# A change to a kernel

A Trainium2 kernel in Tile for eight cores. Each change is traced through the code before it is run; then its result is given, and at the end why.

## The inputs

From the reference program:

~~~python
kernel_name = 'mk_adaln_ffn_d1_seqx_r8_f404a4'
~~~

The reference program's inputs, by name, type and shape, before any split over the cores:

~~~text
x: bfloat16 [128, 32, 512]
cond_128: bfloat16 [128, 128]
fside_S_0: bfloat16 [32]
L0_cond_weight: bfloat16 [32, 8, 9]
L0_cond_c_weight: bfloat16 [32, 128]
L0_ffn_w_gate: bfloat16 [1376, 512]
L0_ffn_w_up: bfloat16 [1376, 512]
L0_ffn_w_down: bfloat16 [512, 1376]
~~~

## The kernel

This version passes the check below.

~~~python
import concourse.bass as bass
import concourse.tile as tile
from concourse import mybir
from concourse.libnrt import PhysicalAddress, get_dma_mask_from_physical
from concourse.replica_groups import logical_to_physical_core_id
BF = mybir.dt.bfloat16
F16 = mybir.dt.float16
F32 = mybir.dt.float32
ALU = mybir.AluOpType
ACTF = mybir.ActivationFunctionType
ET = mybir.EngineType
X = mybir.AxisListType.X
MAGIC = 1536.0
NT = 4
PB = 1280
BLOCKED = (1, 2)
H = 512
INTER = 1376
PADI = 1408
CH = 43
CW = 8 * CH
KT = 11
KA = 6
CORES = ("core_a", "core_b", "hbm")
def input_shard_spec():
    return {
        "x": (CORES, None, None),
        "cond_128": (CORES, None),
        "L0_ffn_w_gate": (CORES, None),
        "L0_ffn_w_up": (CORES, None),
        "L0_ffn_w_down": (CORES, None),
    }
WAVES = [(t, lo, lo + 256) for t in range(3) for lo in (0, 256)]
QUADS = [(t, cb, hb) for t in (3,) for cb in range(2) for hb in range(2)]
NW = 2 + 2 * 4 + len(QUADS)
def kernel(tc, ins, outs):
    nc = tc.nc
    x, cond, fside = ins["x"], ins["cond_128"], ins["fside_S_0"]
    cw, ccw = ins["L0_cond_weight"], ins["L0_cond_c_weight"]
    wg, wu, wd = ins["L0_ffn_w_gate"], ins["L0_ffn_w_up"], ins["L0_ffn_w_down"]
    V, S, P, T = nc.vector, nc.scalar, nc.gpsimd, nc.tensor
    ov = outs[0][:, :, :].rearrange("(r t j) c l -> t (j c) r l", r=8, t=NT)
    with (
        tc.sbuf_pool(name="sb", bufs=1) as sb,
        tc.sbuf_pool(name="work", bufs=2) as wk,
        tc.psum_pool(name="ps", bufs=2) as ps,
    ):
        wl = [sb.tile([128, 8, 2 * 4 * CH], BF, name=f"wl{c}") for c in range(4)]
        wdl = sb.tile([128, 8, 12 * 64], BF, name="wdl")
        rx = [sb.tile([128, 8, hi - lo], BF, name=f"rx{i}") for i, (_, lo, hi) in enumerate(WAVES)]
        rt = [sb.tile([128, 8, 256], BF, name=f"rt{t}{cb}") for t in (3,) for cb in range(2)]
        rq = [rt[cb][64 * hb : 64 * hb + 64] for t, cb, hb in QUADS]
        oq = [sb.tile([128, 128], BF, name=f"oq{t}{cb}{hb}") for t, cb, hb in QUADS]
        with (
            tc.collective(
                replica_groups=[list(range(8))],
                shared_outs=[*[w[:] for w in wl], wdl[:], *[r[:] for r in rx], *[r[:] for r in rt]],
                sems=4 + NW,
            ) as cc,
            tc.manual_schedule(engines={ET.PE, ET.DVE, ET.Activation, ET.SP, ET.Pool}),
        ):
            wraw = sb.tile([86, 4, H], BF, name="wraw")
            x3 = sb.tile([96, 16, 520], BF, name="x3")
            wdraw = sb.tile([64, INTER], BF, name="wdraw")
            xt = sb.tile([128, 3, H], BF, name="xt")
            xg = sb.tile([128, 2, 2, 128], BF, name="xg")
            cwr = sb.tile([32, 8, 9], BF, name="cwr")
            condr = sb.tile([16, 128], BF, name="condr")
            ccr = sb.tile([32, 128], BF, name="ccr")
            biasw = sb.tile([128, 32], BF, name="biasw")
            def load_w(eng, w, a, gu):
                eng.dma_start(wraw[:, 2 * gu + a, :], w[86 * a : 86 * a + 86, :])
            def load_x(eng, t, n0, n1):
                eng.dma_start(
                    x3[32 * t : 32 * t + 32, n0:n1, 4 - t : 516 - t],
                    x[n0:n1, :, :].rearrange("n c l -> c n l"),
                )
            idf = sb.tile([128, 128], F32, name="idf")
            gmask = sb.tile([32, 4], F32, name="gmask")
            dummy = sb.tile([128, 1], F32, name="dummy")
            ones = sb.tile([128, 4], BF, name="ones")
            idb = sb.tile([128, 128], BF, name="idb")
            idh = sb.tile([128, 128], F16, name="idh")
            zer = sb.tile([128, H], BF, name="zer")
            load_w(nc.sync, wg, 0, 0)
            load_w(nc.sync, wu, 0, 1)
            nc.sync.dma_start(cwr[:], cw[:, :, :])
            V.memset(zer[:], 0.0)
            for t in range(3):
                rows = slice(32 * t, 32 * t + 32)
                V.memset(x3[rows, :, 0 : 4 - t], 0.0)
                V.memset(x3[rows, :, 516 - t : 520], 0.0)
            V.memset(dummy[:], 0.0)
            V.memset(biasw[:], 0.0)
            V.memset(ones[:], 1.0)
            load_x(nc.sync, 0, 0, 4)
            load_x(nc.sync, 1, 0, 4)
            load_x(nc.sync, 2, 0, 4)
            for n0, n1 in ((4, 8), (8, 12), (12, 16)):
                for t in range(3):
                    load_x(nc.sync, t, n0, n1)
            S.activation(dummy[:], dummy[:], ACTF.Silu)
            P.memset(gmask[:], 1.0)
            P.memset(idf[:], 0.0)
            P.affine_select(
                out=gmask[:], in_=gmask[:], compare_op=ALU.is_ge, fill=0.0, base=0,
                pattern=[[-8, 4]], channel_multiplier=1,
            )
            P.affine_select(
                out=idf[:], in_=idf[:], compare_op=ALU.not_equal, fill=1.0, base=0,
                pattern=[[-1, 128]], channel_multiplier=1,
            )
            P.affine_select(
                out=gmask[:], in_=gmask[:], compare_op=ALU.is_ge, fill=0.0, base=7,
                pattern=[[8, 4]], channel_multiplier=-1,
            )
            nc.gpsimd.dma_start(condr[:], cond[:, :])
            nc.gpsimd.dma_start(ccr[:], ccw[:, :])
            nc.gpsimd.dma_start(biasw[0:1, :], fside[:].rearrange("(a c) -> a c", a=1))
            V.tensor_copy(idb[:], idf[:])
            V.tensor_copy(idh[:], idf[:])
            wam = sb.tile([86, 2, 2], F32, name="wam")
            wsc = sb.tile([86, 2, 2], F32, name="wsc")
            winv = sb.tile([86, 2, 2], F32, name="winv")
            wq16 = sb.tile([86, 4, H], F16, name="wq16")
            wq = sb.tile([86, 4, H], BF, name="wq")
            mine = sb.tile([128, 4, 2, 4, CH], BF, name="mine")
            def w_max(p, gu, eng=V):
                eng.tensor_reduce(
                    wam[:, p, gu : gu + 1], wraw[:, 2 * gu + p, :], axis=X, op=ALU.max, apply_absolute_value=True
                )
            def w_scale(p):
                V.tensor_scalar(wsc[:, p, :], wam[:, p, :], 1.0 / 127.0, 1e-8, op0=ALU.mult, op1=ALU.max)
                V.reciprocal(winv[:, p, :], wsc[:, p, :])
            def w_round(p, gu, eng):
                a = 2 * gu + p
                if eng is S:
                    S.activation(wq16[:, a, :], wraw[:, a, :], ACTF.Copy, bias=MAGIC, scale=winv[:, p, gu : gu + 1])
                else:
                    eng.tensor_scalar(
                        wq16[:, a, :], wraw[:, a, :], winv[:, p, gu : gu + 1], MAGIC, op0=ALU.mult, op1=ALU.add
                    )
            def w_dequant(p, gu, eng):
                a = 2 * gu + p
                eng.tensor_scalar(
                    wq[:, a, :], wq16[:, a, :], -MAGIC, wsc[:, p, gu : gu + 1], op0=ALU.add, op1=ALU.mult
                )
            pws = {}
            def w_transpose(p, gu):
                a = 2 * gu + p
                pw = ps.tile([128, 4, 86], BF, tag="tp", name="pw")
                for k in range(4):
                    T.transpose(pw[:, k, :], wq[:, a, 128 * k : 128 * k + 128], idb[0:86, 0:86])
                pws[p, gu] = pw
            def w_evac(p, gu, hf, copy):
                copy(mine[:, 2 * p + hf, gu, :, :], pws[p, gu][:, :, CH * hf : CH * hf + CH])
            def w_evac2(p, gu, copy):
                src = pws[p, gu][:].rearrange("p k (hf j) -> p hf k j", hf=2)
                copy(mine[:, 2 * p : 2 * p + 2, gu, :, :], src)
            def w_send(*cs):
                for c in cs:
                    cc.remote_dma_broadcast_einops(
                        wl[c][:], mine[:, c].rearrange("p g k j -> p (g k j)"),
                        remote_sem=cc.sems[c], local_sem=cc.sems[6], repeat="R p f -> S p R f",
                    )
                    cc.wait_inc(cc.sems[c], 16, acquire=[wl[c][:]])
            def w_send0(gu):
                cols = slice(4 * CH * gu, 4 * CH * gu + 4 * CH)
                cc.remote_dma_broadcast_einops(
                    wl[0][:, :, cols], mine[:, 0, gu].rearrange("p k j -> p (k j)"),
                    remote_sem=cc.sems[7 * gu], local_sem=cc.sems[6], repeat="R p f -> S p R f",
                )
                cc.wait_inc(cc.sems[7 * gu], 16, acquire=[wl[0][:, :, cols]])
            def keep_warm(n):
                warm = ps.tile([128, H], F32, tag="u", name="warm")
                for _ in range(n):
                    T.matmul(warm[:], zer[:, 0:128], zer[:], start=True, stop=True)
            w3 = sb.tile([96, 3, 32], BF, name="w3")
            wexp = sb.tile([32, 9, 4, 8], BF, name="wexp")
            ctT = sb.tile([128, 48], BF, name="ctT")
            ctx = sb.tile([128, NT], F32, name="ctx")
            p3s = []
            def conv_weights():
                V.tensor_tensor(
                    wexp[:],
                    cwr[:].rearrange("o c t -> o t c").unsqueeze(2).broadcast_to([32, 9, 4, 8]),
                    gmask[:].unsqueeze(1).unsqueeze(3).broadcast_to([32, 9, 4, 8]),
                    op=ALU.mult,
                )
                p3 = ps.tile([96, 3, 32], BF, tag="dn", name="p3")
                for m in range(3):
                    T.transpose(
                        p3[:, m, :], wexp[:, 3 * m : 3 * m + 3].rearrange("o t g c -> o (t g c)"), idb[0:32, 0:32]
                    )
                S.copy(w3[:], p3[:])
            pcs = []
            def context_t():
                pc = ps.tile([128, 48], BF, tag="tp", name="pc")
                T.transpose(pc[:, 0:16], condr[:], idb[0:16, 0:16])
                T.transpose(pc[:, 16:48], ccr[:], idb[0:32, 0:32])
                pcs.append(pc)
            def context_evac():
                S.copy(ctT[:], pcs[0][:])
            def context():
                pctx = ps.tile([128, NT], F32, tag="u", name="pctx")
                cview = ctT[:, 0:16].rearrange("d (t j) -> d j t", j=4)
                for j in range(4):
                    T.matmul(pctx[32 * j : 32 * j + 32, :], ctT[:, 16:48], cview[:, j, :], start=True, stop=False)
                    T.matmul(pctx[32 * j : 32 * j + 32, :], biasw[:], ones[:], start=False, stop=True)
                S.copy(ctx[:], pctx[:])
            xam = sb.tile([128, NT], F32, name="xam")
            sx = sb.tile([128, NT], F32, name="sx")
            epsx = sb.tile([128, NT], F32, name="epsx")
            xinv = sb.tile([128, NT], F32, name="xinv")
            xqT = [sb.tile([128, 4, 128], BF, name=f"xqT{t}") for t in range(NT)]
            xq = [sb.tile([128, H], F16, name=f"xq{t}") for t in range(NT)]
            xc = [sb.tile([128, H], F32, name=f"xc{t}") for t in range(NT)]
            pcvs, pxs = {}, {}
            def conv(t, lo=0, hi=3):
                if lo == 0:
                    pcvs[t] = ps.tile([128, H], F32, tag=("dn", "dn", "g", "dn")[t], name="pcv")
                pcv = pcvs[t]
                for m in range(lo, hi):
                    for j in range(4):
                        T.matmul(
                            pcv[32 * j : 32 * j + 32, :], w3[:, m, :], x3[:, 4 * t + j, 3 * m : 3 * m + 512],
                            start=(m == 0), stop=(m == 2),
                        )
            def x_bias(t):
                S.activation(xc[t][:], pcvs[t][:], ACTF.Identity, bias=ctx[:, t : t + 1])
            def x_max(t):
                V.tensor_reduce(xam[:, t : t + 1], xc[t][:], axis=X, op=ALU.max, apply_absolute_value=True)
            def x_scale(t):
                c1 = slice(t, t + 1)
                V.tensor_scalar(sx[:, c1], xam[:, c1], 1.0 / 127.0, 1e-8, op0=ALU.mult, op1=ALU.max)
            def x_recip(t):
                V.reciprocal(xinv[:, t : t + 1], sx[:, t : t + 1])
            def x_round(t, eng):
                eng.tensor_scalar(xq[t][:], xc[t][:], xinv[:, t : t + 1], MAGIC, op0=ALU.mult, op1=ALU.add)
            def x_round_half(t, i):
                c = slice(256 * i, 256 * i + 256)
                V.tensor_scalar(xq[t][:, c], xc[t][:, c], xinv[:, t : t + 1], MAGIC, op0=ALU.mult, op1=ALU.add)
            def x_transpose_half(t, i):
                px = ps.tile([128, 2, 128], F16, tag="tp", name="pxh")
                for k in range(2):
                    T.transpose(px[:, k, :], xq[t][:, 128 * (2 * i + k) : 128 * (2 * i + k) + 128], idh[:])
                S.activation(xqT[t][:, 2 * i : 2 * i + 2], px[:], ACTF.Copy, bias=-MAGIC)
            def x_transpose(t):
                px = ps.tile([128, 4, 128], F16, tag="tp", name="px")
                for k in range(4):
                    T.transpose(px[:, k, :], xq[t][:, 128 * k : 128 * k + 128], idh[:])
                pxs[t] = px
            def x_evac(t):
                S.activation(xqT[t][:, 0:2], pxs[t][:, 0:2], ACTF.Copy, bias=-MAGIC)
                S.activation(xqT[t][:, 2:4], pxs[t][:, 2:4], ACTF.Copy, bias=-MAGIC)
            dam = sb.tile([64, 1], F32, name="dam")
            dsc = sb.tile([64, 1], F32, name="dsc")
            dinv = sb.tile([64, 1], F32, name="dinv")
            dq16 = sb.tile([64, INTER], F16, name="dq16")
            dq = sb.tile([64, PADI], BF, name="dq")
            dmine = sb.tile([128, 2, 32, 12], BF, name="dmine")
            dam4 = sb.tile([64, 4], F32, name="dam4")
            def d_max4(i):
                V.tensor_reduce(
                    dam4[:, i : i + 1], wdraw[:, CW * i : CW * i + CW], axis=X, op=ALU.max, apply_absolute_value=True
                )
            def d_max():
                V.tensor_reduce(dam[:], dam4[:], axis=X, op=ALU.max)
            def d_scale():
                V.tensor_scalar(dsc[:], dam[:], 1.0 / 127.0, 1e-8, op0=ALU.mult, op1=ALU.max)
                V.reciprocal(dinv[:], dsc[:])
            def d_quant():
                P.tensor_scalar(dq16[:], wdraw[:], dinv[:], MAGIC, op0=ALU.mult, op1=ALU.add)
                P.tensor_scalar(
                    dq[:, 0:INTER].rearrange("p (c r j) -> p c r j", c=4, r=8),
                    dq16[:].rearrange("p (r c j) -> p c r j", c=4, r=8),
                    -MAGIC, dsc[:], op0=ALU.add, op1=ALU.mult,
                )
            dsum = sb.tile([64, 4], F32, name="dsum")
            djunk = sb.tile([64, INTER], BF, name="djunk")
            def d_sum():
                S.activation(djunk[:], dq[:, 0:INTER], ACTF.Copy, accum_out=dsum[:, 0:1])
            def d_parts():
                for i in range(3):
                    part = dq[:, INTER + i : INTER + i + 1]
                    P.tensor_scalar(part, dsum[:, i : i + 1], -1.0, None, op0=ALU.mult)
                    if i < 2:
                        P.tensor_tensor(dsum[:, i + 1 : i + 2], dsum[:, i : i + 1], part, op=ALU.add)
            tbd = sb.tile([64, 4, 32, 12], BF, name="tbd")
            def d_blocks():
                pairs = tbd[:].bitcast(F32).rearrange("p q j m -> p m q j")
                V.transpose(pairs[:, 0:5], dq[:, 0:PB].bitcast(F32).rearrange("p (m q j) -> p m q j", m=5, q=4))
                V.transpose(tbd[:, 0:3, :, 10], dq[:, PB : PB + 96].rearrange("p (q j) -> p q j", q=3))
            def d_block_last():
                V.transpose(tbd[:, 3, :, 10], dq[:, PB + 96 : PADI])
            def d_spread(copy, lo, hi):
                for i in range(lo, hi):
                    q, b = i // 2, i % 2
                    to = dmine[32 * q : 32 * q + 32, b].rearrange("i j k -> i (j k)")
                    frm = tbd[32 * b : 32 * b + 32, q].rearrange("i j k -> i (j k)")
                    copy(to.bitcast(F32), frm.bitcast(F32))
            def d_send():
                cc.remote_dma_broadcast_einops(
                    wdl[:], dmine[:].rearrange("p b j k -> p (b j k)"), remote_sem=cc.sems[4], local_sem=cc.sems[6], repeat="R p f -> S p R f"
                )
                cc.wait_inc(cc.sems[4], 16, acquire=[wdl[:]])
            h = [sb.tile([128, PADI], F32, name=f"h{t}") for t in range(NT)]
            ham = sb.tile([128, NT, 4], F32, name="ham")
            pus, sgs = {}, {}
            def gu_g(c, t):
                wv = wl[c][:].rearrange("p r (g k j) -> p g k r j", g=2, k=4)
                pg = ps.tile([128, CW], F32, tag="g", name="pg")
                for k in range(4):
                    T.matmul(pg[:], xqT[t][:, k, :], wv[:, 0, k], start=(k == 0), stop=(k == 3))
                sg = wk.tile([128, CW], F32, name="sg")
                sgs[c, t] = (pg, sg)
            def gu_silu(c, t):
                pg, sg = sgs[c, t]
                S.activation(sg[:], pg[:], ACTF.Silu, scale=sx[:, t : t + 1])
            def gu_u(c, t, inside=None):
                wv = wl[c][:].rearrange("p r (g k j) -> p g k r j", g=2, k=4)
                pu = ps.tile([128, CW], F32, tag="u", name="pu")
                for k in range(4):
                    if k == 1 and inside:
                        inside()
                    T.matmul(pu[:], xqT[t][:, k, :], wv[:, 1, k], start=(k == 0), stop=(k == 3))
                pus[c, t] = pu
            def gu_mm(c, t):
                gu_g(c, t)
                gu_silu(c, t)
                gu_u(c, t)
            def gu_mul(c, t):
                V.tensor_tensor(h[t][:, CW * c : CW * c + CW], pus[c, t][:], sgs[c, t][1][:], op=ALU.mult)
            def gu_max(c, t):
                V.tensor_reduce(
                    ham[:, t, c : c + 1], h[t][:, CW * c : CW * c + CW], axis=X, op=ALU.max, apply_absolute_value=True
                )
            def gu(c, t):
                gu_mm(c, t)
                gu_mul(c, t)
                gu_max(c, t)
            hscq = sb.tile([128, 2], F32, name="hscq")
            def spread(t):
                for hb in range(2):
                    rows = slice(64 * hb, 64 * hb + 64)
                    for g in range(2):
                        P.tensor_tensor(
                            hscq[64 * g : 64 * g + 64, hb : hb + 1], hs[rows, t : t + 1], sx[rows, t : t + 1],
                            op=ALU.mult,
                        )
            hm = sb.tile([128, NT], F32, name="hm")
            hpre = sb.tile([128, NT], F32, name="hpre")
            hs = sb.tile([128, NT], F32, name="hs")
            hsc = sb.tile([128, NT], F32, name="hsc")
            hinv = sb.tile([128, NT], F32, name="hinv")
            hq = [wk.tile([128, PADI], F16, name="hq") for t in range(NT)]
            hT = {t: sb.tile([128, KT, 128], BF, name=f"hT{t}") for t in (0, 3)}
            tb = [wk.tile([128, 4, 32, 12], F16, name="tb") for _ in BLOCKED]
            hD = {t: sb.tile([128, 4, 32, 12], F16, name=f"hD{t}") for t in BLOCKED}
            def kcols(ap, k):
                if k == KT - 1:
                    return ap[:, PB:PADI]
                lo = 256 * (k // 2) + k % 2
                return ap[:, lo : lo + 255 : 2]
            def lhs(t, k, b0=0, b1=4):
                if t not in BLOCKED:
                    return hT[t][:, k, 32 * b0 : 32 * b1]
                return hD[t][:].rearrange("p b j k -> p k (b j)")[:, k, 32 * b0 : 32 * b1]
            def h_blocks(t, q0=0, q1=4):
                n = BLOCKED.index(t)
                pairs = tb[n][:].bitcast(F32).rearrange("p q j m -> p m q j")
                frm = hq[t][:, 0:PB].bitcast(F32).rearrange("p (m q j) -> p m q j", m=5, q=4)
                V.transpose(pairs[:, 0:5, q0:q1], frm[:, :, q0:q1])
                V.transpose(tb[n][:, q0:q1, :, 10], hq[t][:, PB + 32 * q0 : PB + 32 * q1].rearrange("p (q j) -> p q j", j=32))
            def h_spread(t, copy, lo, hi):
                n = BLOCKED.index(t)
                for i in range(lo, hi):
                    q, b = i // 4, i % 4
                    to = hD[t][32 * q : 32 * q + 32, b].rearrange("i j k -> i (j k)")
                    frm = tb[n][32 * b : 32 * b + 32, q].rearrange("i j k -> i (j k)")
                    copy(to.bitcast(F32), frm.bitcast(F32))
            def h_max3(t):
                V.tensor_reduce(hm[:, t : t + 1], ham[:, t, 0:3], axis=X, op=ALU.max)
            def h_pre(t):
                c1 = slice(t, t + 1)
                V.tensor_scalar(hpre[:, c1], hm[:, c1], 1.0 / 127.0, epsx[:, c1], op0=ALU.mult, op1=ALU.max)
            def h_scale(t):
                c1 = slice(t, t + 1)
                V.tensor_scalar(hs[:, c1], ham[:, t, 3:4], 1.0 / 127.0, hpre[:, c1], op0=ALU.mult, op1=ALU.max)
                if t == NT - 1:
                    spread(t)
            def h_recip(t):
                V.reciprocal(hinv[:, t : t + 1], hs[:, t : t + 1])
            Q1, Q2 = 768, PADI
            def h_round(t):
                c1 = slice(t, t + 1)
                if t < NT - 1:
                    V.tensor_tensor(hsc[:, c1], hs[:, c1], sx[:, c1], op=ALU.mult)
                if t < 2:
                    half = PADI // 2
                    S.activation(hq[t][:, half:], h[t][:, half:], ACTF.Copy, bias=MAGIC, scale=hinv[:, c1])
                    P.tensor_scalar(hq[t][:, 0:half], h[t][:, 0:half], hinv[:, c1], MAGIC, op0=ALU.mult, op1=ALU.add)
                    return
                if t == 2:
                    S.activation(hq[t][:, 512:], h[t][:, 512:], ACTF.Copy, bias=MAGIC, scale=hinv[:, c1])
                    P.tensor_scalar(
                        hq[t][:, 0:512], h[t][:, 0:512], hinv[:, c1], MAGIC, op0=ALU.mult, op1=ALU.add
                    )
                    return
                S.activation(hq[t][:, Q1:Q2], h[t][:, Q1:Q2], ACTF.Copy, bias=MAGIC, scale=hinv[:, c1])
                for a, b in ((0, 256), (256, Q1)):
                    V.tensor_scalar(hq[t][:, a:b], h[t][:, a:b], hinv[:, c1], MAGIC, op0=ALU.mult, op1=ALU.add)
            pts = {}
            def h_transpose(t):
                tags = ("tp", "tp")
                for i, (lo, hi) in enumerate(((0, KA), (KA, KT))):
                    pt = ps.tile([128, KA, 128], F16, tag=tags[i], name="pt")
                    for k in range(lo, hi):
                        T.transpose(pt[:, k - lo, :], kcols(hq[t], k), idh[:])
                    pts[t, i] = pt
            def h_evac_a(t):
                V.tensor_scalar(hT[t][:, 0:KA, :], pts[t, 0][:], MAGIC, 127.0, op0=ALU.subtract, op1=ALU.min)
            def h_evac_b(t):
                S.activation(hT[t][:, KA:KT, :], pts[t, 1][:, 0 : KT - KA, :], ACTF.Copy, bias=-MAGIC)
            PIECES = ((0, 1), (1, 3), (3, 6), (6, 8), (8, 11))
            def h_transpose_last(t):
                for i, (lo, hi) in enumerate(PIECES):
                    pt = ps.tile([128, hi - lo, 128], F16, tag=("tp", "tp", "u", "u", "g")[i], name="ptl")
                    for k in range(lo, hi):
                        T.transpose(pt[:, k - lo, :], kcols(hq[t], k), idh[:])
                    pts[t, i] = pt
            def h_evac_last(t):
                for i, (lo, hi) in enumerate(PIECES):
                    if i in (2, 4):
                        V.tensor_scalar(hT[t][:, lo:hi, :], pts[t, i][:], MAGIC, 127.0, op0=ALU.subtract, op1=ALU.min)
                    else:
                        S.activation(hT[t][:, lo:hi, :], pts[t, i][:], ACTF.Copy, bias=-MAGIC)
            dv = wdl[:].rearrange("p r (o k) -> p k r o", k=12)
            dns = {}
            def down_mm(w, lo, hi):
                t, base, end = WAVES[w]
                if lo == base:
                    dns[w] = ps.tile([128, end - base], F32, tag="dn", name="dn")
                for k in range(KT):
                    T.matmul(
                        dns[w][:, lo - base : hi - base], lhs(t, k), dv[:, k, lo // 64 : hi // 64, :],
                        start=(k == 0), stop=(k == KT - 1),
                    )
            def down(w):
                t, lo, hi = WAVES[w]
                down_mm(w, lo, hi)
                down_out(w)
            def down_out(w):
                t, lo, hi = WAVES[w]
                dn = dns[w]
                V.scalar_tensor_tensor(
                    rx[w][:, 0, :], dn[:], hsc[:, t : t + 1], xt[:, t, lo:hi], op0=ALU.mult, op1=ALU.add
                )
            def down_q(i):
                t, cb, hb = QUADS[i]
                dn = ps.tile([128, 128], F32, tag=("dn", "g")[i // 2], name="dnq")
                for k in range(KT):
                    for g in range(2):
                        o = 4 * cb + 2 * g
                        T.matmul(
                            dn[64 * g : 64 * g + 64, :], lhs(t, k, 2 * hb, 2 * hb + 2),
                            dv[:, k, o : o + 2, :], start=(k == 0), stop=(k == KT - 1),
                        )
                V.scalar_tensor_tensor(
                    oq[i][:], dn[:], hscq[:, hb : hb + 1], xg[:, cb, hb, :],
                    op0=ALU.mult, op1=ALU.add,
                )
                wave(
                    [(rq[i][:, :, 128 * g : 128 * g + 128], oq[i][64 * g : 64 * g + 64, :]) for g in range(2)],
                    rq[i], ov[t][64 * hb : 64 * hb + 64, :, 256 * cb : 256 * cb + 256],
                )
            def gather(w):
                t, lo, hi = WAVES[w]
                n = 128 if t == 0 else 64
                for p in range(0, 128, n):
                    land = rx[w][p : p + n, :, :]
                    wave([(land, land[:, 0, :])], land, ov[t][p : p + n, :, lo:hi])
            def wsem(w):
                return cc.sems[(0, 7, 1, 5)[w] if w < 4 else 4 + w]
            pending, sent_parts = [], []
            def wave(parts, land, dest):
                pending.append((len(sent_parts), parts, land, dest))
                sent_parts.append(len(parts))
            def flush():
                sent = cc.sems[6]
                last = pending[-1][0] == NW - 1
                for arm in tc.SwitchCoreId([ET.Pool, ET.SP], n=128):
                    rank = arm.logical % 8
                    base = arm.logical - rank
                    for w, parts, land, dest in pending:
                        sem = wsem(w)
                        if rank == 0:
                            if len(parts) > 1:
                                for to, frm in parts:
                                    P.tensor_copy(to[:, 0, :], frm)
                            total = 0
                            for r in range(1, 8):
                                ph = logical_to_physical_core_id(base + r)
                                total += get_dma_mask_from_physical(ph, int(arm)).bit_count()
                            cc.wait_inc(sem, total * len(parts), acquire=[land[:, 1:8, :]])
                            nc.sync.dma_start(dest, land)
                        else:
                            ph = logical_to_physical_core_id(base)
                            dst = PhysicalAddress.from_phys(ph)
                            mask = get_dma_mask_from_physical(int(arm), ph)
                            for to, frm in parts:
                                cc.remote_dma(
                                    to[:, rank, :], frm, remote_sem=sem, local_sem=sent,
                                    pid=dst.pnc, routing_id=dst.rid, dma_engine_mask=mask,
                                )
                    if rank and last:
                        cc.wait_inc(sent, sum(sent_parts) * mask.bit_count(), block_collective=True)
                pending.clear()
            keep_warm(7)
            w_max(0, 0)
            conv_weights()
            keep_warm(1)
            w_max(0, 1)
            w_scale(0)
            w_round(0, 0, V)
            w_round(0, 1, V)
            w_dequant(0, 0, V)
            w_dequant(0, 1, V)
            conv(0, 0, 1)
            context_t()
            context_evac()
            conv(0, 1, 3)
            context()
            x_bias(0)
            w_transpose(0, 0)
            w_evac(0, 0, 0, V.tensor_copy)
            w_send0(0)
            w_transpose(0, 1)
            w_evac(0, 1, 0, V.tensor_copy)
            w_send0(1)
            V.memset(wraw[:, 1:4:2, 0:2], 0.0)
            load_w(nc.sync, wg, 1, 0)
            load_w(nc.sync, wu, 1, 1)
            conv(1)
            x_max(0)
            w_evac(0, 0, 1, V.tensor_copy)
            x_bias(1)
            x_scale(0)
            w_evac(0, 1, 1, V.tensor_copy)
            w_send(1)
            nc.gpsimd.dma_start(wdraw[:], wd[:, :])
            conv(2)
            x_bias(2)
            x_recip(0)
            x_round(0, V)
            V.memset(xt[:, :, 0:2], 0.0)
            nc.sync.dma_start(xt[:], x[0:12, :, :].rearrange("(t j) c l -> (j c) t l", t=3))
            conv(3, 0, 2)
            x_max(1)
            x_transpose_half(0, 0)
            x_transpose_half(0, 1)
            conv(3, 2, 3)
            x_bias(3)
            x_scale(1)
            x_recip(1)
            x_round(1, V)
            x_max(2)
            x_scale(2)
            x_recip(2)
            gu_g(0, 0)
            x_max(3)
            x_round(2, P)
            x_scale(3)
            x_recip(3)
            x_round(3, P)
            x_transpose(1)
            x_evac(1)
            gu_silu(0, 0)
            gu_u(0, 0)
            w_max(1, 0)
            gu_mul(0, 0)
            w_max(1, 1)
            gu_g(0, 1)
            x_transpose(2)
            x_evac(2)
            gu_silu(0, 1)
            gu_u(0, 1)
            gu_max(0, 0)
            w_scale(1)
            gu_mul(0, 1)
            d_max4(0)
            w_round(1, 0, P)
            w_round(1, 1, P)
            w_dequant(1, 0, P)
            w_dequant(1, 1, P)
            V.memset(dq[:, INTER:PADI], 0.0)
            for t in range(NT):
                P.memset(h[t][:, INTER:PADI], 0.0)
            for b in [*tb, tbd]:
                P.memset(b[:, :, :, 11:12], 0.0)
            gu_g(0, 2)
            x_transpose(3)
            x_evac(3)
            gu_silu(0, 2)
            gu_u(0, 2)
            gu_max(0, 1)
            gu_mul(0, 2)
            d_max4(1)
            gu_mm(0, 3)
            gu_max(0, 2)
            gu_mul(0, 3)
            gu_mm(1, 0)
            w_transpose(1, 0)
            w_transpose(1, 1)
            w_evac2(1, 0, V.tensor_copy)
            w_evac2(1, 1, V.tensor_copy)
            w_send(2, 3)
            d_max4(2)
            gu_mul(1, 0)
            d_max4(3)
            d_max()
            d_scale()
            d_quant()
            gu_mm(1, 1)
            gu_mul(1, 1)
            gu_max(0, 3)
            gu_max(1, 0)
            gu_mm(1, 2)
            gu_mul(1, 2)
            gu_max(1, 1)
            V.tensor_scalar(epsx[:], xinv[:], 1e-8, None, op0=ALU.mult)
            gu_mm(1, 3)
            gu_mul(1, 3)
            gu_max(1, 2)
            d_blocks()
            gu_g(2, 0)
            gu_silu(2, 0)
            gu_u(2, 0)
            gu_mul(2, 0)
            d_spread(V.tensor_copy, 0, 2)
            d_sum()
            d_parts()
            d_spread(S.copy, 5, 6)
            d_spread(P.tensor_copy, 2, 5)
            for g in range(2):
                for cb in range(2):
                    lo = 256 * cb + 128 * g
                    nc.sync.dma_start(
                        xg[64 * g : 64 * g + 64, cb],
                        x[12:16, :, lo : lo + 128].rearrange("(h j) c l -> (j c) h l", h=2),
                    )
            gu_max(2, 0)
            gu_mm(3, 0)
            h_max3(0)
            h_pre(0)
            gu_mul(3, 0)
            gu_max(3, 0)
            gu_mm(2, 1)
            d_block_last()
            h_scale(0)
            d_spread(S.copy, 6, 7)
            d_spread(P.tensor_copy, 7, 8)
            d_send()
            h_recip(0)
            h_round(0)
            gu_mul(2, 1)
            gu_max(2, 1)
            gu_mm(3, 1)
            h_max3(1)
            h_pre(1)
            gu_mul(3, 1)
            gu_max(3, 1)
            h_scale(1)
            h_recip(1)
            gu_mm(2, 2)
            h_round(1)
            h_transpose(0)
            h_evac_a(0)
            h_evac_b(0)
            gu_mul(2, 2)
            gu_mm(3, 2)
            h_blocks(1)
            h_spread(1, P.tensor_copy, 0, 8)
            h_spread(1, S.copy, 10, 16)
            gu_mul(3, 2)
            gu_max(2, 2)
            h_max3(2)
            h_pre(2)
            gu_max(3, 2)
            h_scale(2)
            h_recip(2)
            down(0)
            h_round(2)
            gu_max(1, 3)
            cc.wait_inc(cc.sems[6], 6 * nc.gpsimd.remote_dma_broadcast_local_sem_inc, block_collective=True)
            gather(0)
            flush()
            h_spread(1, P.tensor_copy, 8, 10)
            down(1)
            gather(1)
            flush()
            gu_mm(2, 3)
            h_blocks(2, 0, 2)
            h_blocks(2, 2, 4)
            h_spread(2, P.tensor_copy, 0, 4)
            h_spread(2, P.tensor_copy, 8, 11)
            gu_mul(2, 3)
            h_spread(2, V.tensor_copy, 11, 12)
            gu_g(3, 3)
            gu_silu(3, 3)
            gu_u(3, 3)
            h_spread(2, S.copy, 4, 8)
            h_spread(2, S.copy, 12, 16)
            down(2)
            gather(2)
            gu_mul(3, 3)
            gu_max(2, 3)
            down(3)
            gather(3)
            flush()
            h_max3(3)
            gu_max(3, 3)
            h_pre(3)
            h_scale(3)
            h_recip(3)
            down(4)
            gather(4)
            h_round(3)
            down(5)
            gather(5)
            h_transpose_last(3)
            h_evac_last(3)
            for i in range(4):
                down_q(i)
            flush()
~~~

## The check

Each version is built for the chip and then run in the instruction-level simulator with its race detector on. The run must end, and the outputs must be finite and agree with the reference within bounds. A version can fail by a data race, a semaphore race, a deadlock, NaN or inf, wrong values, a read of memory that it has not written, or a refusal by the build. The simulator fills memory that was never written with NaN and refuses most reads of bytes that still belong to an earlier tile. Tile gives a tile its slot at its first write; tiles of one tag take their slots in the order in which the code first writes them, while other ready work may be reordered; a deadlock over slots is found when the kernel is built. The race detector takes semaphore waits and drains, with what follows from them, as order. Queue order serves between TensorE's matmuls and transposes, except in the row-tile case below; on another engine it does not order a compute instruction's write after an earlier compute instruction's read, whatever the distance. It also counts as data races, when nothing orders them, two engines on one PSUM bank and 32-partition quadrant, reads included; two matmuls from different row tiles of one tiling mode into one bank and quadrant; and two Pool instructions in which different Q7 cores both read or both write the same 16 partitions, the cores being counted from each operand's start partition. A wait on an engine's compute instruction covers its earlier compute instructions. Most reads of SBUF or PSUM bytes last written under another tensor's name are refused, padding included.

## Change 1, to the kernel above

~~~diff
--- before.py
+++ after.py
@@ -13,7 +13,7 @@
 MAGIC = 1536.0
 NT = 4
 PB = 1280
-BLOCKED = (1, 2)
+BLOCKED = (0, 1, 2)
 H = 512
 INTER = 1376
 PADI = 1408
@@ -354,8 +354,8 @@
             hsc = sb.tile([128, NT], F32, name="hsc")
             hinv = sb.tile([128, NT], F32, name="hinv")
             hq = [wk.tile([128, PADI], F16, name="hq") for t in range(NT)]
-            hT = {t: sb.tile([128, KT, 128], BF, name=f"hT{t}") for t in (0, 3)}
-            tb = [wk.tile([128, 4, 32, 12], F16, name="tb") for _ in BLOCKED]
+            hT = {t: sb.tile([128, KT, 128], BF, name=f"hT{t}") for t in (3,)}
+            tb = [sb.tile([128, 4, 32, 12], F16, name=f"tb{t}") for t in BLOCKED]
             hD = {t: sb.tile([128, 4, 32, 12], F16, name=f"hD{t}") for t in BLOCKED}
             def kcols(ap, k):
                 if k == KT - 1:
@@ -402,9 +402,9 @@
                     P.tensor_scalar(hq[t][:, 0:half], h[t][:, 0:half], hinv[:, c1], MAGIC, op0=ALU.mult, op1=ALU.add)
                     return
                 if t == 2:
-                    S.activation(hq[t][:, 512:], h[t][:, 512:], ACTF.Copy, bias=MAGIC, scale=hinv[:, c1])
-                    P.tensor_scalar(
-                        hq[t][:, 0:512], h[t][:, 0:512], hinv[:, c1], MAGIC, op0=ALU.mult, op1=ALU.add
+                    S.activation(hq[t][:, 704:], h[t][:, 704:], ACTF.Copy, bias=MAGIC, scale=hinv[:, c1])
+                    V.tensor_scalar(
+                        hq[t][:, 0:704], h[t][:, 0:704], hinv[:, c1], MAGIC, op0=ALU.mult, op1=ALU.add
                     )
                     return
                 S.activation(hq[t][:, Q1:Q2], h[t][:, Q1:Q2], ACTF.Copy, bias=MAGIC, scale=hinv[:, c1])
@@ -669,52 +669,58 @@
             h_max3(1)
             h_pre(1)
             gu_mul(3, 1)
+            h_blocks(0)
+            h_spread(0, S.copy, 0, 2)
+            h_spread(0, P.tensor_copy, 2, 5)
             gu_max(3, 1)
             h_scale(1)
             h_recip(1)
             gu_mm(2, 2)
+            gu_mm(3, 2)
             h_round(1)
-            h_transpose(0)
-            h_evac_a(0)
-            h_evac_b(0)
             gu_mul(2, 2)
-            gu_mm(3, 2)
+            gu_mul(3, 2)
+            h_spread(0, P.tensor_copy, 5, 9)
+            h_spread(0, S.copy, 9, 13)
+            h_spread(0, V.tensor_copy, 13, 16)
+            gu_g(2, 3)
+            gu_silu(2, 3)
+            gu_u(2, 3)
             h_blocks(1)
-            h_spread(1, P.tensor_copy, 0, 8)
-            h_spread(1, S.copy, 10, 16)
-            gu_mul(3, 2)
             gu_max(2, 2)
+            gu_mul(2, 3)
+            h_spread(1, P.tensor_copy, 0, 6)
+            gu_max(3, 2)
             h_max3(2)
             h_pre(2)
-            gu_max(3, 2)
             h_scale(2)
             h_recip(2)
+            gu_g(3, 3)
+            gu_silu(3, 3)
+            gu_u(3, 3)
+            h_spread(1, S.copy, 10, 16)
             down(0)
             h_round(2)
-            gu_max(1, 3)
             cc.wait_inc(cc.sems[6], 6 * nc.gpsimd.remote_dma_broadcast_local_sem_inc, block_collective=True)
             gather(0)
             flush()
-            h_spread(1, P.tensor_copy, 8, 10)
+            h_spread(1, P.tensor_copy, 6, 8)
+            gu_mul(3, 3)
+            h_spread(1, V.tensor_copy, 8, 10)
             down(1)
             gather(1)
             flush()
-            gu_mm(2, 3)
             h_blocks(2, 0, 2)
             h_blocks(2, 2, 4)
             h_spread(2, P.tensor_copy, 0, 4)
             h_spread(2, P.tensor_copy, 8, 11)
-            gu_mul(2, 3)
             h_spread(2, V.tensor_copy, 11, 12)
-            gu_g(3, 3)
-            gu_silu(3, 3)
-            gu_u(3, 3)
             h_spread(2, S.copy, 4, 8)
             h_spread(2, S.copy, 12, 16)
+            gu_max(2, 3)
             down(2)
             gather(2)
-            gu_mul(3, 3)
-            gu_max(2, 3)
+            gu_max(1, 3)
             down(3)
             gather(3)
             flush()
~~~

### Trace

**Step 1. The hunks in order.**
- `BLOCKED = (0, 1, 2)`: tile 0 joins the block-transposed path, so `BLOCKED.index` now gives 0, 1, 2 for tiles 0, 1, 2.
- `hT` keeps only key 3. `tb` becomes three `sb` tiles with their own names instead of two slots of `wk` tag `tb`. `hD` gains `hD0`.
- `h_round(2)`: the split moves from 512 to 704, and the lower part moves from Pool to VectorE.
- Schedule: `h_transpose(0)`, `h_evac_a(0)` and `h_evac_b(0)` go, while `h_blocks(0)` and its spreads come in. The matmuls of (3,2), (2,3) and (3,3) move earlier. The muls and maxes of tiles 2 and 3 and the spreads of tile 1 are redistributed, and `gu_max(1, 3)` moves after `down(2)`.

**Step 2. Is there SBUF space?** `tb` and `hD` each take 4·32·12·2 = 3072 bytes per tile, and `hT0` was 11·128·2 = 2816. Growth is 3072 + 3072 − 2816 = 3328 bytes. The large tiles sum roughly as follows: `wl` 22016, `wdl` 12288, `rx` and `rt` 32768, `x3` 16640, `h` 22528, `xqT`/`xq`/`xc` 16384, `tb` and `hD` 18432, and the rest about 51000. That is near 192000 bytes, against about 208 KiB (212992) usable in the Trainium skill's SBUF page. The margin is well over 5 KiB.

**Step 3. Does tile 0 still reach its matmul with every byte written?** `lhs(0, k)` now takes `hD[0]`, so `hT[0]` is never looked up. The only remaining `hT` users are `lhs(3, …)` and `h_evac_last(3)`. `h_blocks(0)` writes `pairs[:, 0:5]`, which is columns 0 to 9, and then column 10. Column 11 is written by `for b in [*tb, tbd]: P.memset(b[:, :, :, 11:12], 0.0)`, and the list now includes the third tile. The spreads of tile 0 cover 0–2 S, 2–5 P, 5–9 P, 9–13 S and 13–16 V, so all sixteen blocks are present before `down(0)`. Tile 1: P 0–6, S 10–16, P 6–8, V 8–10, complete before `down(2)`. Tile 2: P 0–4, P 8–11, V 11–12, S 4–8, S 12–16, complete before `down(4)`.

**Step 4. Do the values stay right without `-MAGIC` on tile 0?** The old evacuation subtracted 1536, and the block path leaves it in. `d_parts` puts the negative sum of each `dq` row, in three pieces, into the pad columns from `INTER`. In tile 0 `P.memset(h[t][:, INTER:PADI], 0.0)` makes the matching `hq[0]` pad entries 0·hinv + 1536 = 1536. The sum of 1536·dq therefore cancels against the pads, as for tiles 1 and 2. The k order is the same: pair columns 256m + 2·row + parity match `kcols`. `hsc[:, 0]` is still formed in `h_round(0)`.

The bitcast copies carry fp16 pairs with high half near 0x66xx. The pair (10, 11) has a zero high half, a subnormal fp32. Would an engine flush it? S, P and V each already copy such pairs in `h_spread(2, …)` with identical form, and that version matches the reference. New users of the pair are the same instruction on the same engines.

**Step 5. Are the reductions complete before their readers?** `h_max3(2)` needs maxes (0,2), (1,2), (2,2). The last is issued after `h_blocks(1)`, before it. `h_scale(2)` needs `gu_max(3, 2)`, two lines above `h_pre(2)`. `h_max3(3)` needs `ham[:, 3, 0:3]`: `gu_max(0, 3)` is early, `gu_max(2, 3)` precedes `down(2)`, and `gu_max(1, 3)` precedes `down(3)`. `gu_max(3, 3)` precedes `h_scale(3)`. Each max follows its mul.

**Step 6. Can the slots deadlock?** Tag `u`, two banks: (2,2), (3,2), (2,3), (3,3).
- `pu(2,2)` and `pu(3,2)` take the banks after `gu_mul(2, 1)` and `gu_mul(3, 1)`.
- `pu(2,3)` needs `gu_mul(2, 2)` and `pu(3,3)` needs `gu_mul(3, 2)`; both are written before the matmuls that wait.
- The tail's two `ptl` in `u` need the muls of (2,3) and (3,3), both before `down(1)`.

The `sg` slots follow the same muls, with `gu_silu(2, 3)` after `gu_mul(2, 2)`. Tag `g` is freed by each silu at once. Tag `tp` only loses tiles. `dn` keeps its order. Every wait points to an earlier line, so engine order gives no cycle.

**Step 7. Is the `hq` slot reuse ordered?** `hq[2]` takes the slot of `hq[0]`, whose reader is now `h_blocks(0)` on VectorE. `h_round(2)` now also writes 0:704 from VectorE, and queue order there does not order a write after a read. A semaphore wait, direct or through other engines, or an explicit drain is needed. `h_spread(0, S.copy, 9, 13)` waits for `h_blocks(0)`. `gu_silu(2, 3)` is later on S, and `gu_mul(2, 3)` on V waits for that silu, before `h_round(2)`. A wait on S covers its earlier copies, so the read is ordered. The S write of 704: needs V's transpose by slot release.

`hq[3]` over `hq[1]`: `h_spread(1, S.copy, 10, 16)` waits for `h_blocks(1)`, `down(2)` waits for that spread, and `down_out(2)` on V waits for the matmul, ahead of `h_round(3)`. Ordered as well.

**Step 8. New operands and Pool pairs.** V's fp32-to-fp16 `tensor_scalar` in SBUF has the form already used in `h_round(3)`. No VectorE instruction here has two SBUF tensor inputs that start in different quadrants, so the two-quadrant hazard does not arise. Pool spreads read and write 32-partition blocks that start at multiples of 32, so cores 0 and 1 always take the same 16-partition halves. The full-height memset writes column 11 of `tb`, while the spreads only read `tb`; that write-to-read pair is a tracked dependency.

**Step 9. Semaphores and waves.** The `cc.sems[6]` wait, `gather(0)` and the flush order are unchanged. Reuse of `sems[0]` by wave 0 still follows `wdl` from every core through `down(0)`, and rank 0 sends that after the earlier Pool waits. Pool work between flushes waits only on local work. No cross-core loop appears.

**Step 10. Weighing.** No fault stands. The riskiest new access is VectorE's write of `hq[2][:, 0:704]` over bytes its own `h_blocks(0)` read. It is closed by `gu_mul(2, 3)` waiting on S after `h_spread(0, S.copy, 9, 13)`. The forecast is that the version should pass.

Verdict before the run: it passes the check (chance of passing: 88 in 100).

### Result

The version passed the check.

## Why change 1 passed

A near version deadlocked:

~~~text
concourse.bass_interp.DeadlockException: Deadlock detected!
Tile tb_233 (needed by I-438, InstMemset from kernel.py::600) is waiting for a slot of tag 'tb' (without tag= or offset=, a tile's tag is its name) of pool 'work' (bufs=2); all of that tag's slots are held by tb_231, tb_232.
If the tiles on a line above must be live at the same time, raise bufs= for their tag or give some of them another tag.
Core 0, ins I-439, InstMemset from kernel.py::600 deadlocked waiting for instruction I-438, InstMemset from kernel.py::600 to start in instruction I-439
[cut]
~~~

From that version to this one:

~~~diff
--- before.py
+++ after.py
@@ -356,5 +356,5 @@
             hq = [wk.tile([128, PADI], F16, name="hq") for t in range(NT)]
             hT = {t: sb.tile([128, KT, 128], BF, name=f"hT{t}") for t in (3,)}
-            tb = [wk.tile([128, 4, 32, 12], F16, name="tb") for _ in BLOCKED]
+            tb = [sb.tile([128, 4, 32, 12], F16, name=f"tb{t}") for t in BLOCKED]
             hD = {t: sb.tile([128, 4, 32, 12], F16, name=f"hD{t}") for t in BLOCKED}
             def kcols(ap, k):
~~~

The easiest place to break was the slots of `tb`. `for b in [*tb, tbd]: P.memset(b[:, :, :, 11:12], 0.0)` first-writes every `tb` tile, and `BLOCKED = (0, 1, 2)` makes that three. The line that holds is `tb = [sb.tile([128, 4, 32, 12], F16, name=f"tb{t}") for t in BLOCKED]`: each tile has its own name, so its own tag and slot.

The near version differs in that line alone, with `wk.tile(..., name="tb")` in a pool of `bufs=2`. The message says `tb_233` waits for a slot "held by tb_231, tb_232", at a memset (I-438), and the next memset, I-439, waits behind it.

Neither holder can be released. `tb_231`, likely tile 0's, is still to be read by `h_spread(0, P.tensor_copy, 2, 5)`, a later Pool instruction behind the blocked memset, since Pool's order is manual. `tb_232`, likely tile 1's, has its Pool spreads later still. That a tile takes its slot at its first write is in the check's terms; that the two earlier tiles still hold theirs is in the message.

The kernel before the change was protected by having only two `BLOCKED` tiles for two slots.

The trace in hindsight. The forecast was right, but the decisive risk was not tested. Step 1 records `tb` leaving "two slots of `wk` tag `tb`" and step 3 sees the memset list gain a third tile, yet step 6 asks about `u`, `sg`, `g`, `tp` and `dn`, never the old `tb` tag.

Step 9 is false in "rank 0 sends that after the earlier Pool waits": `cc.wait_inc(cc.sems[7 * gu], 16, acquire=...)` lacks `block_collective`, so Pool executes no wait. The order comes from `d_spread(V.tensor_copy, 0, 2)`, queued on VectorE after `gu_mul(2, 0)`, whose matmuls follow TensorE's first reads of `wl[0]`.

Recounted and right: 3328 bytes of growth, the spread ranges, and step 7's chains. The result settles the `hq` reuse and the pair copies for the simulator only; chip not run.

To carry over. When a list of pool tiles grows and a loop first-writes all of them before any is read, count the tiles against `bufs` of their tag, and check whether the reads that would free a slot are queued behind the blocked write on the same manually ordered engine.
